# A change to a kernel

A Trainium2 kernel in raw Bass. Each change is traced through the code before it is run; then its result is given, and at the end why.

## The inputs

From the reference program:

~~~python
kernel_name = 'mk_seq_preln_d1_jaxref_r8_ef38d2'
~~~

The reference program's inputs, by name, type and shape:

~~~text
L0_attn_x: float32 [4, 512, 128]
L0_attn_Wq: float32 [128, 1024]
L0_attn_Wk: float32 [128, 1024]
L0_attn_Wv: float32 [128, 1024]
L0_attn_Wr: float32 [1024, 128]
L0_ffn_Wqkv: float32 [6, 128, 3072]
L0_ffn_q_scale: float32 [6, 64]
L0_ffn_k_scale: float32 [6, 64]
L0_ffn_Wo: float32 [6, 1024, 128]
L0_ffn_ln_g: float32 [6, 128]
L0_ffn_ln_b: float32 [6, 128]
L0_ffn_W1: float32 [6, 128, 682]
L0_ffn_b1: float32 [6, 682]
L0_ffn_W2: float32 [6, 341, 128]
L0_ffn_b2: float32 [6, 128]
~~~

## The kernel

This version passes the check below. Parts that the changes do not touch are left out, as marked.

~~~python
from contextlib import ExitStack
import concourse.bass as bass
from concourse import mybir
F32 = mybir.dt.float32
BF16 = mybir.dt.bfloat16
ALU = mybir.AluOpType
ACT = mybir.ActivationFunctionType
AX = mybir.AxisListType
P = 128
E = 128
HEADS = 16
DH = 64
INNER = HEADS * DH
PAIRS = HEADS // 2
BATCH = 4
SEQ = 512
TPB = SEQ // P
TILES = BATCH * TPB
DEPTH = 6
WIN = 32
GRP = 2 * WIN
SPAN = GRP + WIN
HG = 4
# ... lines 24 to 27 left out
PENALTY = -50.0
FORBID = -1e25
SCALE = 0.125
QK_SCALE = 8.0
LN_EPS = 1e-5
NORM2_EPS = 1e-24
UP_FIRST = 2
class Sig:
    def __init__(self, nc, ctx, name, per, owner, lag=1):
        self.sem = ctx.enter_context(nc.semaphore(name))
        self.per, self.owner, self.lag = per, owner, lag
    def at(self, unit, event=None):
        n = self.per - 1 if event is None else event
        return (unit + self.lag) * self.per + n + 1
def build(nc, x, wq, wk, wv, wr, wqkv, qscale, kscale, wo, lng, lnb, w1, b1, w2, b2, rot, out):
    pe, act, dve, pool, sp = nc.tensor, nc.scalar, nc.vector, nc.gpsimd, nc.sync
    with ExitStack() as keep:
        def sb(name, shape, dt=F32, ctx=keep):
            return ctx.enter_context(nc.sbuf_tensor(name, shape, dt))
        bank = [keep.enter_context(nc.psum_tensor(f'bank{i}', [P, 512], F32)) for i in range(8)]
        X = sb('X', [P, TILES, E])
        XM = sb('XM', [P, TILES, E])
        ident = sb('ident', [P, P])
        s_c = keep.enter_context(nc.semaphore('s_const'))
        passed = {}
        def settle(eng):
            k = str(eng.engine)
            if k not in passed:
                passed[k] = keep.enter_context(nc.semaphore(f'passed{len(passed)}'))
            eng.sem_inc(passed[k], 1)
        identb = sb('identb', [P, P], BF16)
        stats = sb('stats', [P, TPB, 6])
        mv = sb('mv', [P, TPB, 2])
        veps = sb('veps', [P, TPB])
        rstd = sb('rstd', [P, TPB])
        mhalf = sb('mhalf', [P, 64])
        def in_dma(engine, sem, dst, src):
            engine.dma_start(dst, src).then_inc(sem, 16)
        x_t = x.rearrange('b (t p) e -> p (b t) e', p=P)
        out_t = out.rearrange('b (t p) e -> p (b t) e', p=P)
        band = sb('band', [P, 2, HG, SPAN], BF16)
        XT = sb('XT', [P, SEQ + 1])
        XT2 = sb('XT2', [P, SEQ + 1])
        VN = [sb(f'VN{i}', [P, INNER]) for i in range(2)]
# ... lines 72 to 456 stand in the diff
            WQKV = sbl('WQKV', [P, 2, 3 * INNER])
            WO = sbl('WO', [P, 2, PAIRS, E])
            W1 = sbl('W1', [P, 2, 2 * FF])
            W2 = sbl('W2', [P, 2, len(FFC), E])
            QKS = sbl('QKS', [P, 2, 2, DH])
            B1 = sbl('B1', [P, 2, 2 * FF])
            B2 = sbl('B2', [P, 2, E])
            ROT = sbl('ROT', [P, 4, TPB, DH])
            RT = sbl('RT', [P, 4, TPB, DH])
# ... lines 466 to 487 left out
            s_i = ctx.enter_context(nc.semaphore('s_i'))
            s_m = ctx.enter_context(nc.semaphore('s_m'))
            s_w = ctx.enter_context(nc.semaphore('s_w'))
# ... lines 491 to 496 left out
            l_x_staged = sig('xs', 1, 'act')
# ... lines 498 to 1205 left out
            def dve_slot(s, t, last=False, with_ffn=True, first=False, after=False):
                ps, pt = (s, t - 1) if t else (s - 1, TPB - 1)
# ... lines 1208 to 1283 left out
            def pool_slot(s, t, last=False, with_ffn=True, first=False, after=False):
                ps, pt = (s, t - 1) if t else (s - 1, TPB - 1)
# ... lines 1286 to 1309 left out
            def dve_ln2(b):
                for t in range(TPB):
                    dve.bn_stats(stats[:, t, :], X[:, b * TPB + t, :]).then_inc(lst.sem, 1)
                dve.wait_ge(lst.sem, lst.at(b, TPB - 1))
                settle(dve)
                for t in range(TPB):
                    i = dve.bn_aggr(mv[:, t, :], stats[:, t, :])
# ... lines 1317 to 1319 left out
                dve.tensor_scalar(veps[:, :], mv[:, :, 1], LN_EPS, None, ALU.add).then_inc(lve.sem, 1)
                dve.wait_ge(lrs.sem, lrs.at(b))
                for t in range(TPB):
                    xt = X[:, b * TPB + t, :]
                    dve.tensor_scalar(xt, xt, mv[:, t, 0:1], rstd[:, t:t + 1], ALU.subtract, ALU.mult).then_inc(lx.sem, 1)
            def pool_ln2(b):
                pool.wait_ge(lve.sem, lve.at(b))
# ... lines 1327 to 1333 stand in the diff
                for c in range(6):
                    pe_front_chunk(0, 0, c)
                for t in range(TPB):
                    pe_slot(0, t, with_ffn=False, first=t == 0)
                with pe.Fori(0, STEPS - 2) as i:
                    for t in range(TPB):
                        pe_slot(1 + i, t)
                for t in range(TPB - 1):
                    pe_slot(STEPS - 1, t)
                pe_slot(STEPS - 1, TPB - 1, last=True)
# ... lines 1344 to 1350 stand in the diff
                act_front_x(0, 0)
                for c in range(6):
                    act_front_chunk(0, 0, c)
# ... lines 1354 to 1358 left out
                with act.Fori(0, STEPS - 2) as i:
# ... lines 1360 to 1366 left out
            def dve_layers_program():
                i = dve.tensor_copy(XM[:, :, :], X[:, :, :])
                i.then_inc(s_m, 1)
# ... lines 1370 to 1376 stand in the diff
                dve_front_x(0, 0)
                for k in range(2):
# ... lines 1379 to 1387 left out
                with dve.Fori(0, STEPS - 2) as i:
# ... lines 1389 to 1394 left out
                dve_ffn_alone(STEPS - 1)
            def pool_layers_program():
# ... lines 1397 to 1403 stand in the diff
                    for c in (2 * k, 2 * k + 1):
                        pool_front_products(0, 0, c)
# ... lines 1406 to 1410 left out
                with pool.Fori(0, STEPS - 2) as i:
# ... lines 1412 to 1418 left out
            def sp_layers_program():
                in_dma(sp, s_i, ROT[:, :, :, :], rot.rearrange('k (t p) d -> p k t d', p=P))
                in_dma(sp, s_i, LGB[0:DEPTH, :], lng)
                in_dma(sp, s_i, LGB[DEPTH:2 * DEPTH, :], lnb)
# ... lines 1423 to 1429 stand in the diff
                            sp_place_v(first + i, t)
                with sp.Fori(0, DEPTH - 1) as l:
                    for t in range(TPB + 1):
                        sp_place_v(l * BATCH + t // TPB, t % TPB)
                    sp.wait_ge(f_x_done.sem, f_x_done.at(l * BATCH - 1))
                    sp.wait_ge(l_cos_table.sem, l_cos_table.at(l * BATCH))
                    sp.wait_ge(s_w, (l + 1) * 16 * NW)
                    load_layer(sp, bass.ds(l + 1, 1), (l + 1) % 2, s_w)
                    for t in range(1, TPB):
                        sp_place_v(l * BATCH + 1, t)
                    steps_v(l * BATCH + 2, BATCH - 2)
                steps_v((DEPTH - 1) * BATCH, BATCH)
                sp.wait_ge(s_w, DEPTH * 16 * NW)
                sp.wait_ge(s_i, 48)
                for t in (TPB - 2, TPB - 1):
                    v_placed(sp, STEPS - 1, t)
            with nc.Block() as block:
                @block.tensor
                def _(pe_queue):
                    for s in [x for x in sigs if x.owner == 'pe']:
                        pe.sem_inc(s.sem, s.lag * s.per)
                    pe_layers_program()
                @block.scalar
                def _(act_queue):
                    for s in [x for x in sigs if x.owner == 'act']:
                        act.sem_inc(s.sem, s.lag * s.per)
                    act_layers_program()
                @block.vector
                def _(dve_queue):
                    for s in [x for x in sigs if x.owner == 'dve']:
                        dve.sem_inc(s.sem, s.lag * s.per)
                    dve_layers_program()
                @block.gpsimd
                def _(pool_queue):
                    for s in [x for x in sigs if x.owner == 'pool']:
                        pool.sem_inc(s.sem, s.lag * s.per)
                    pool_layers_program()
                @block.sync
                def _(sp_queue):
                    for s in [x for x in sigs if x.owner == 'sp']:
                        sp.sem_inc(s.sem, s.lag * s.per)
                    sp_layers_program()
        with ExitStack() as ctx:
            s_o = ctx.enter_context(nc.semaphore('s_o'))
            s_d = ctx.enter_context(nc.semaphore('s_d'))
            def dve_out_program():
                for b in range(BATCH):
                    r = slice(b * TPB, (b + 1) * TPB)
                    dve.tensor_tensor(XM[:, r, :], XM[:, r, :], X[:, r, :], ALU.add).then_inc(s_o, 1)
            def sp_out_program():
                for b in range(BATCH):
                    r = slice(b * TPB, (b + 1) * TPB)
                    sp.wait_ge(s_o, b + 1)
                    sp.dma_start(out_t[:, r, :], XM[:, r, :]).then_inc(s_d, 16)
                sp.wait_ge(s_d, 16 * BATCH)
            with nc.Block() as block:
                @block.tensor
                def _(pe_queue):
                    pass
                @block.scalar
                def _(act_queue):
                    pass
                @block.vector
                def _(dve_queue):
                    dve_out_program()
                @block.gpsimd
                def _(pool_queue):
                    pass
                @block.sync
                def _(sp_queue):
                    sp_out_program()
# ... lines 1501 to 1503 left out
def rotary_constants():
# ... lines 1505 to 1511 left out
    base = ((half + f(0.4 * DH)) / f(1.4 * DH)).astype(f)
    power = ((pos - SEQ // 2) / f(WIN // 2)).astype(f)
    scale = np.power(base[None, :].astype(np.float64), power[:, None])
    scale = np.concatenate([scale, scale], -1)
    sign = np.where(np.arange(DH) < DH // 2, -1.0, 1.0)
# ... lines 1517 to 1534 left out
~~~

## The check

Each version is built for the chip and then run in the instruction-level simulator with its race detector on. The run must end, and the outputs must be finite and agree with the reference within bounds. A version can fail by a data race, a semaphore race, a deadlock, NaN or inf, wrong values, a read of memory that it has not written, or a refusal by the build. The simulator fills memory that was never written with NaN and refuses most reads of bytes that still belong to an earlier tile.

## Change 1, to the kernel above

~~~diff
--- before.py
+++ after.py
@@ -72,385 +72,340 @@
         none = sb('none', [WIN, INNER])
         KZL = sb('KZL', [P, PAIRS, 2, WIN + SEQ])
         s_k = keep.enter_context(nc.semaphore('s_k'))
-        def clear_and_mask(eng):
-            eng.memset(KZL[:, :, :, :], 0.0).then_inc(s_k, 1)
-            eng.memset(XT[:, :], 0.0).then_inc(s_k, 1)
-            eng.memset(XT2[:, :], 0.0).then_inc(s_k, 1)
-            eng.memset(band[:, :, :, :], 0.0).then_inc(s_k, 1)
-            eng.memset(none[:, :], 0.0).then_inc(s_k, 1)
-            eng.memset(VN[1][:, :], 0.0).then_inc(s_k, 1)
-            eng.wait_ge(s_k, 6)
-            n = 6
-            for grp in range(2):
-                rows = slice(grp * GRP, (grp + 1) * GRP)
-                bm = band[rows, :, :, :].rearrange('p k h j -> p (k h) j')
-                for base, sign in ((0, 1), (WIN, -1)):
-                    eng.affine_select(out=bm, in_=bm, compare_op=ALU.is_ge, fill=FORBID, base=base, pattern=[[0, 2 * HG], [sign, SPAN]], channel_multiplier=-sign).then_inc(s_k, 1)
-                    n += 1
-                    eng.wait_ge(s_k, n)
-            eng.memset(band[0:GRP, 0, :, 0:WIN], FORBID).then_inc(s_k, 1)
+        UNITS = BATCH * PAIRS
+        STEPS1 = UNITS * TPB
+        AHEAD = 3
+        FAR = 3.0e38
+        def since(n):
+            return max(n, 0)
         with ExitStack() as ctx:
             def sbl(name, shape, dt=F32):
                 return sb(name, shape, dt, ctx)
+            def event(name):
+                return ctx.enter_context(nc.semaphore(name))
             W0 = sbl('W0', [P, 3, INNER])
             WR = sbl('WR', [P, PAIRS, E])
             XNT = sbl('XNT', [P, BATCH * SEQ])
             XN0 = sbl('XN0', [P, TPB, E])
-            WP = [sbl(f'WP{i}', [P, 3, P]) for i in range(2)]
-            XNS = [sbl(f'XNS{i}', [P, SEQ]) for i in range(2)]
             QT = [sbl(f'QT{i}', [P, SEQ]) for i in range(2)]
-            KZ = [sbl(f'KZ{i}', [P, 2, SEQ]) for i in range(2)]
-            V = [sbl(f'V{i}', [P, TPB, P]) for i in range(2)]
-            PR = [sbl(f'PR{i}', [P, SEQ]) for i in range(2)]
+            KT = [sbl(f'KT{i}', [P, SEQ]) for i in range(2)]
+            V = [sbl(f'V{i}', [P, TPB, P]) for i in range(3)]
+            PR = [[sbl(f'PR{i}{e}', [P, SEQ]) for e in range(2)] for i in range(4)]
             PTS = [[sbl(f'PTS{i}{e}', [P, TPB, SEQ]) for e in range(2)] for i in range(2)]
             OT = sbl('OT', [P, SEQ])
-            NM = sbl('NM', [P, 8])
-            RS = sbl('RS', [P, 8])
-            RI = sbl('RI', [P, 8])
-            causal = sbl('causal', [P, SEQ], BF16)
-            s_in = ctx.enter_context(nc.semaphore('s_x'))
-            s_w0 = ctx.enter_context(nc.semaphore('s_w0'))
-            ln_stats_done = Sig(nc, ctx, 'lnst', 5, 'dve')
-            ln_var_done = Sig(nc, ctx, 'lnve', 1, 'dve')
-            ln_rstd_done = Sig(nc, ctx, 'lnrs', 1, 'pool')
-            ln_scaled = Sig(nc, ctx, 'lnxn', 4, 'dve')
-            ln_turned = Sig(nc, ctx, 'lntr', 1, 'pe')
-            ln_kept = Sig(nc, ctx, 'lnev', 1, 'act')
-            def pe_ln_program():
-                with pe.Fori(0, BATCH) as b:
-                    pe.wait_ge(s_c, 9)
-                    pe.wait_ge(ln_scaled.sem, ln_scaled.at(b))
-                    pe.wait_ge(ln_kept.sem, ln_kept.at(b - 1))
-                    for t in range(TPB):
-                        i = pe.transpose(bank[7][:, t * P:(t + 1) * P], XN0[:, t, :], ident[:, :])
-                    i.then_inc(ln_turned.sem, 1)
-            def act_ln_program():
-                with act.Fori(0, BATCH) as b:
-                    act.wait_ge(ln_turned.sem, ln_turned.at(b))
-                    act.activation(XNT[:, bass.ds(b * SEQ, SEQ)], bank[7][:, :], ACT.Copy).then_inc(ln_kept.sem, 1)
-            def dve_ln_program():
-                with dve.Fori(0, BATCH) as b:
-                    dve.wait_ge(s_in, 32)
-                    for t in range(TPB):
-                        dve.bn_stats(stats[:, t, :], X[:, b * TPB + t, :]).then_inc(ln_stats_done.sem, 1)
-                    for t in range(TPB):
-                        dve.wait_ge(ln_stats_done.sem, ln_stats_done.at(b, t))
-                        settle(dve)
-                        i = dve.bn_aggr(mv[:, t, :], stats[:, t, :])
-                    i.then_inc(ln_stats_done.sem, 1)
-                    dve.wait_ge(ln_stats_done.sem, ln_stats_done.at(b))
-                    dve.wait_ge(ln_rstd_done.sem, ln_rstd_done.at(b - 1))
-                    dve.tensor_scalar(veps[:, :], mv[:, :, 1], LN_EPS, None, ALU.add).then_inc(ln_var_done.sem, 1)
-                    dve.wait_ge(ln_rstd_done.sem, ln_rstd_done.at(b))
-                    dve.wait_ge(ln_turned.sem, ln_turned.at(b - 1))
-                    for t in range(TPB):
-                        dve.tensor_scalar(XN0[:, t, :], X[:, b * TPB + t, :], mv[:, t, 0:1], rstd[:, t:t + 1], ALU.subtract, ALU.mult).then_inc(ln_scaled.sem, 1)
-            def pool_ln_program():
+            NM = sbl('NM', [P, 4, 2])
+            RS = sbl('RS', [P, 4, 2])
+            RI = sbl('RI', [P, 4, 2])
+            causal = sbl('causal', [P, SEQ + 3 * P])
+            s_x = [event(f's_x{b}') for b in range(BATCH)]
+            s_wqkv = [event(f's_w{i}') for i in range(3)]
+            s_wr = event('s_wr')
+            s_own = event('ln_stats')
+            s_var = event('ln_var')
+            s_rstd = event('ln_rstd')
+            s_xn = event('ln_scaled')
+            s_xt = event('ln_turned')
+            s_xnt = event('ln_kept')
+            s_q = event('q_done')
+            s_kd = event('k_done')
+            s_v = event('v_done')
+            s_qkept = event('q_kept')
+            s_kkept = event('k_kept')
+            s_vkept = event('v_kept')
+            s_s = event('scores_done')
+            s_max = event('max_done')
+            s_exp = event('exp_done')
+            s_recip = event('recip_done')
+            s_norm = event('probs_normed')
+            s_turn = event('probs_turned')
+            s_pt = [event(f'probs_kept{e}') for e in range(2)]
+            s_av = event('values_done')
+            s_okept = event('values_kept')
+            s_y = event('out_done')
+            s_res = event('residual_added')
+            def pe_ln_turn(b):
+                pe.wait_ge(s_xn, TPB * (b + 1))
+                if b:
+                    pe.wait_ge(s_vkept, PAIRS * (b - 1) + 7)
+                else:
+                    pe.wait_ge(s_c, 7)
+                for t in range(TPB):
+                    i = pe.transpose(bank[7][:, t * P:(t + 1) * P], XN0[:, t, :], ident[:, :])
+                i.then_inc(s_xt, 1)
+            def pe_project_q(u):
+                b, p = divmod(u, PAIRS)
+                if p == 0:
+                    pe.wait_ge(s_xnt, b + 1)
+                if u == 0:
+                    pe.wait_ge(s_wqkv[0], 16)
+                pe.wait_ge(s_okept, since(u - 2))
+                pe.matmul(bank[6][:, :], W0[:, 0, p * P:(p + 1) * P], XNT[:, b * SEQ:(b + 1) * SEQ], start=True, stop=True).then_inc(s_q, 1)
+            def pe_project_k(u):
+                b, p = divmod(u, PAIRS)
+                if u == 0:
+                    pe.wait_ge(s_wqkv[1], 16)
+                if u >= 3:
+                    pe.wait_ge(s_res, u - 2)
+                else:
+                    pe.wait_ge(s_vkept, u)
+                pe.matmul(bank[7][:, :], W0[:, 1, p * P:(p + 1) * P], XNT[:, b * SEQ:(b + 1) * SEQ], start=True, stop=True).then_inc(s_kd, 1)
+            def pe_project_v(u):
+                b, p = divmod(u, PAIRS)
+                if u == 0:
+                    pe.wait_ge(s_wqkv[2], 16)
+                pe.wait_ge(s_kkept, u + 1)
+                for t in range(TPB):
+                    i = pe.matmul(bank[7][:, t * P:(t + 1) * P], XNT[:, b * SEQ + t * P:b * SEQ + (t + 1) * P], W0[:, 2, p * P:(p + 1) * P], start=True, stop=True)
+                i.then_inc(s_v, 1)
+            def pe_scores(g):
+                u, j = divmod(g, TPB)
+                if j == 0:
+                    pe.wait_ge(s_qkept, u + 1)
+                    pe.wait_ge(s_kkept, u + 1)
+                pe.wait_ge(s_max, since(2 * g - 2))
+                for e in range(2):
+                    h = slice(e * DH, (e + 1) * DH)
+                    pe.matmul(bank[2 * (g % 2) + e][:, :], QT[u % 2][h, j * P:(j + 1) * P], KT[u % 2][h, :], start=True, stop=True).then_inc(s_s, 1)
+            def pe_turn(g):
+                for e in range(2):
+                    pe.wait_ge(s_norm, 2 * g + e + 1)
+                    pe.wait_ge(s_pt[e], g)
+                    for k in range(TPB):
+                        i = pe.transpose(bank[4 + e][:, k * P:(k + 1) * P], PR[g % 4][e][:, k * P:(k + 1) * P], ident[:, :])
+                    i.then_inc(s_turn, 1)
+            def pe_values(u, k):
+                if k == 0:
+                    pe.wait_ge(s_vkept, u + 1)
+                    pe.wait_ge(s_pt[0], TPB * (u + 1))
+                    pe.wait_ge(s_pt[1], TPB * (u + 1))
+                    pe.wait_ge(s_qkept, min(u + 3, UNITS))
+                for e in range(2):
+                    i = pe.matmul(bank[6][e * DH:(e + 1) * DH, :], V[u % 3][:, k, e * DH:(e + 1) * DH], PTS[u % 2][e][:, k, :], start=k == 0, stop=k == TPB - 1)
+                if k == TPB - 1:
+                    i.then_inc(s_av, 1)
+            def pe_project_out(u):
+                if u == 0:
+                    pe.wait_ge(s_wr, 16)
+                pe.wait_ge(s_okept, u + 1)
+                pe.wait_ge(s_vkept, min(u + 3, UNITS))
+                if u % PAIRS == 4 and u < UNITS - PAIRS:
+                    pe.wait_ge(s_xnt, u // PAIRS + 2)
+                for t in range(TPB):
+                    i = pe.matmul(bank[7][:, t * P:(t + 1) * P], OT[:, t * P:(t + 1) * P], WR[:, u % PAIRS, :], start=True, stop=True)
+                i.then_inc(s_y, 1)
+            def pe_dense_program():
+                pe_ln_turn(0)
+                for g in range(-5, STEPS1 + TPB):
+                    u, j = divmod(g, TPB)
+                    if 0 <= g + AHEAD < STEPS1:
+                        pe_scores(g + AHEAD)
+                    if 0 <= g < STEPS1:
+                        pe_turn(g)
+                    if j == 0:
+                        if u + 1 < UNITS:
+                            pe_project_k(u + 1)
+                        if u >= 1:
+                            pe_values(u - 1, 0)
+                    if j == 1:
+                        if u + 1 < UNITS:
+                            pe_project_v(u + 1)
+                        if u >= 1:
+                            pe_values(u - 1, 1)
+                    if j == 2:
+                        if u >= 1:
+                            pe_values(u - 1, 2)
+                            pe_values(u - 1, 3)
+                        if 0 <= u < UNITS - PAIRS and u % PAIRS == 5:
+                            pe_ln_turn(u // PAIRS + 1)
+                    if j == 3:
+                        if u >= 1:
+                            pe_project_out(u - 1)
+                        if u + 2 < UNITS:
+                            pe_project_q(u + 2)
+            def act_ln_keep(b):
+                act.wait_ge(s_xt, b + 1)
+                act.activation(XNT[:, b * SEQ:(b + 1) * SEQ], bank[7][:, :], ACT.Copy).then_inc(s_xnt, 1)
+            def act_keep_q(u):
+                act.wait_ge(s_q, u + 1)
+                act.wait_ge(s_s, since(8 * (u - 1)))
+                act.activation(QT[u % 2][:, :], bank[6][:, :], ACT.Copy).then_inc(s_qkept, 1)
+            def act_keep_v(u):
+                act.wait_ge(s_v, u + 1)
+                act.wait_ge(s_av, since(u - 2))
+                act.activation(V[u % 3][:, :, :], bank[7][:, :].rearrange('p (t d) -> p t d', t=TPB), ACT.Copy).then_inc(s_vkept, 1)
+            def act_keep_values(u):
+                act.wait_ge(s_av, u + 1)
+                act.wait_ge(s_y, u)
+                act.activation(OT[:, :], bank[6][:, :], ACT.Copy).then_inc(s_okept, 1)
+            def act_keep_probs(g):
+                u, j = divmod(g, TPB)
+                act.wait_ge(s_turn, 2 * g + 2)
+                act.wait_ge(s_av, since(u - 1))
+                act.activation(PTS[u % 2][1][:, :, j * P:(j + 1) * P], bank[5][:, :].rearrange('p (k q) -> p k q', k=TPB), ACT.Copy).then_inc(s_pt[1], 1)
+            def act_exp(g, e):
+                act.wait_ge(s_max, 2 * g + e + 1)
+                act.activation(PR[g % 4][e][:, :], PR[g % 4][e][:, :], ACT.Exp, bias=NM[:, g % 4, e:e + 1], scale=-1.0, accum_out=RS[:, g % 4, e:e + 1]).then_inc(s_exp, 1)
+            def act_dense_program():
+                act_ln_keep(0)
+                for g in range(-5, STEPS1 + TPB):
+                    u, j = divmod(g, TPB)
+                    if j == 0 and u + 1 < UNITS:
+                        act_keep_q(u + 1)
+                    if j == 2 and u + 1 < UNITS:
+                        act_keep_v(u + 1)
+                    if j == 3:
+                        if u >= 1:
+                            act_keep_values(u - 1)
+                        if 0 <= u < UNITS - PAIRS and u % PAIRS == 5:
+                            act_ln_keep(u // PAIRS + 1)
+                    if 0 <= g < STEPS1:
+                        act_keep_probs(g)
+                    if 0 <= g + AHEAD < STEPS1:
+                        act_exp(g + AHEAD, 0)
+                        act_exp(g + AHEAD, 1)
+            def dve_ln_stats(b):
+                dve.wait_ge(s_x[b], 16)
+                for t in range(TPB):
+                    dve.bn_stats(stats[:, t, :], X[:, b * TPB + t, :]).then_inc(s_own, 1)
+            def dve_ln_var(b):
+                dve.wait_ge(s_own, 5 * b + 4)
+                for t in range(TPB):
+                    i = dve.bn_aggr(mv[:, t, :], stats[:, t, :])
+                i.then_inc(s_own, 1)
+                dve.wait_ge(s_own, 5 * b + 5)
+                dve.tensor_scalar(veps[:, :], mv[:, :, 1], LN_EPS, None, ALU.add).then_inc(s_var, 1)
+            def dve_ln_scale(b, t):
+                dve.wait_ge(s_rstd, b + 1)
+                dve.wait_ge(s_xt, b)
+                dve.tensor_scalar(XN0[:, t, :], X[:, b * TPB + t, :], mv[:, t, 0:1], rstd[:, t:t + 1], ALU.subtract, ALU.mult).then_inc(s_xn, 1)
+            def dve_keep_k(u):
+                dve.wait_ge(s_kd, u + 1)
+                dve.wait_ge(s_s, since(8 * (u - 1)))
+                dve.tensor_scalar(KT[u % 2][:, :], bank[7][:, :], SCALE, None, ALU.mult).then_inc(s_kkept, 1)
+            def dve_mask_max(g, e):
+                j = g % TPB
+                if g == 0 and e == 0:
+                    dve.wait_ge(s_c, 7)
+                dve.wait_ge(s_s, 2 * g + e + 1)
+                dve.wait_ge(s_turn, since(2 * (g - 4) + e + 1))
+                dve.tensor_tensor_reduce(out=PR[g % 4][e][:, :], in0=bank[2 * (g % 2) + e][:, :], in1=causal[:, 3 * P - j * P:3 * P - j * P + SEQ], scale=-1.0, scalar=FAR, op0=ALU.add, op1=ALU.min, accum_out=NM[:, g % 4, e:e + 1]).then_inc(s_max, 1)
+            def dve_reciprocal(g):
+                dve.wait_ge(s_exp, 2 * g + 2)
+                dve.wait_ge(s_norm, since(2 * (g - 4) + 2))
+                dve.reciprocal(RI[:, g % 4, :], RS[:, g % 4, :]).then_inc(s_recip, 1)
+            def dve_keep_probs(g):
+                u, j = divmod(g, TPB)
+                dve.wait_ge(s_turn, 2 * g + 1)
+                dve.wait_ge(s_av, since(u - 1))
+                dve.tensor_copy(PTS[u % 2][0][:, :, j * P:(j + 1) * P], bank[4][:, :].rearrange('p (k q) -> p k q', k=TPB)).then_inc(s_pt[0], 1)
+            def dve_residual(u):
+                b = u // PAIRS
+                dve.wait_ge(s_y, u + 1)
+                dve.wait_ge(s_res, u)
+                xb = X[:, b * TPB:(b + 1) * TPB, :]
+                dve.tensor_tensor(xb, xb, bank[7][:, :].rearrange('p (t e) -> p t e', t=TPB), ALU.add).then_inc(s_res, 1)
+            def dve_dense_program():
+                dve_ln_stats(0)
+                dve_ln_var(0)
+                for t in range(TPB):
+                    dve_ln_scale(0, t)
+                for g in range(-5, STEPS1 + TPB + 1):
+                    u, j = divmod(g, TPB)
+                    if j == 0 and u >= 2:
+                        dve_residual(u - 2)
+                    if 0 <= g + AHEAD < STEPS1:
+                        dve_mask_max(g + AHEAD, 0)
+                    if 0 <= g + AHEAD - 1 < STEPS1:
+                        dve_reciprocal(g + AHEAD - 1)
+                    if 0 <= g + AHEAD < STEPS1:
+                        dve_mask_max(g + AHEAD, 1)
+                    if 0 <= g < STEPS1:
+                        dve_keep_probs(g)
+                    if j == 0 and u + 1 < UNITS:
+                        dve_keep_k(u + 1)
+                    if 0 <= u < UNITS - PAIRS:
+                        b, p = divmod(u, PAIRS)
+                        if p == 1 and j == 1:
+                            dve_ln_stats(b + 1)
+                        if p == 1 and j == 3:
+                            dve_ln_var(b + 1)
+                        if p in (3, 4) and j in (1, 3):
+                            dve_ln_scale(b + 1, 2 * (p - 3) + j // 2)
+            def pool_constants():
                 pool.memset(ident[:, :], 0.0).then_inc(s_c, 1)
                 pool.memset(identb[:, :], 0.0).then_inc(s_c, 1)
                 pool.memset(causal[:, :], 0.0).then_inc(s_c, 1)
                 pool.memset(mhalf[:, :], -0.5).then_inc(s_c, 1)
-                for i in range(2):
-                    pool.memset(KZ[i][:, :, :], 0.0).then_inc(s_c, 1)
-                pool.wait_ge(s_c, 6)
+                pool.wait_ge(s_c, 4)
                 for m in (ident, identb):
                     pool.affine_select(out=m[:, :], in_=m[:, :], compare_op=ALU.not_equal, fill=1.0, base=0, pattern=[[-1, P]], channel_multiplier=1).then_inc(s_c, 1)
-                pool.affine_select(out=causal[:, :], in_=causal[:, :], compare_op=ALU.is_ge, fill=PENALTY, base=0, pattern=[[-1, SEQ]], channel_multiplier=1).then_inc(s_c, 1)
-                with pool.Fori(0, BATCH) as b:
-                    pool.wait_ge(s_c, 9)
-                    pool.wait_ge(ln_var_done.sem, ln_var_done.at(b))
-                    pool.tensor_tensor(rstd[:, :], veps[:, :], mhalf[:, 0:TPB], ALU.pow).then_inc(ln_rstd_done.sem, 1)
-            def sp_ln_program():
-                for i in range(2):
-                    in_dma(sp, s_in, X[:, 8 * i:8 * i + 8, :], x_t[:, 8 * i:8 * i + 8, :])
+                pool.affine_select(out=causal[:, :], in_=causal[:, :], compare_op=ALU.is_ge, fill=PENALTY, base=3 * P, pattern=[[-1, SEQ + 3 * P]], channel_multiplier=1).then_inc(s_c, 1)
+            def pool_ln_rstd(b):
+                pool.wait_ge(s_var, b + 1)
+                pool.tensor_tensor(rstd[:, :], veps[:, :], mhalf[:, 0:TPB], ALU.pow).then_inc(s_rstd, 1)
+            def pool_normalise(g, e):
+                pool.wait_ge(s_recip, g + 1)
+                pool.tensor_scalar(PR[g % 4][e][:, :], PR[g % 4][e][:, :], RI[:, g % 4, e:e + 1], 1.0, ALU.mult, ALU.mult).then_inc(s_norm, 1)
+            def pool_clear(i, g):
+                if i < PAIRS:
+                    pool.memset(KZL[:, i, :, :], 0.0).then_inc(s_k, 1)
+                if i == PAIRS:
+                    pool.memset(XT[:, :], 0.0).then_inc(s_k, 1)
+                    pool.memset(XT2[:, :], 0.0).then_inc(s_k, 1)
+                if i == PAIRS + 1:
+                    pool.memset(band[:, :, :, :], 0.0).then_inc(s_k, 1)
+                if i == PAIRS + 2:
+                    pool.memset(none[:, :], 0.0).then_inc(s_k, 1)
+                if i == PAIRS + 3:
+                    pool.memset(VN[1][:, :], 0.0).then_inc(s_k, 1)
+                if i >= PAIRS + 4 and i < PAIRS + 8:
+                    grp, m = divmod(i - PAIRS - 4, 2)
+                    base, sign = ((0, 1), (WIN, -1))[m]
+                    bm = band[grp * GRP:(grp + 1) * GRP, :, :, :].rearrange('p k h j -> p (k h) j')
+                    pool.wait_ge(s_k, i + 1)
+                    pool.wait_ge(s_norm, 2 * (g + AHEAD))
+                    pool.affine_select(out=bm, in_=bm, compare_op=ALU.is_ge, fill=FORBID, base=base, pattern=[[0, 2 * HG], [sign, SPAN]], channel_multiplier=-sign).then_inc(s_k, 1)
+                    pool.wait_ge(s_k, i + 2)
+                if i == PAIRS + 8:
+                    pool.wait_ge(s_norm, 2 * (g + AHEAD))
+                    pool.memset(band[0:GRP, 0, :, 0:WIN], FORBID).then_inc(s_k, 1)
+                    pool.wait_ge(s_k, i + 2)
+            def pool_dense_program():
+                pool_constants()
+                pool_ln_rstd(0)
+                for g in range(-2, STEPS1):
+                    u, j = divmod(g, TPB)
+                    if 0 <= g + AHEAD - 1 < STEPS1:
+                        pool_normalise(g + AHEAD - 1, 0)
+                        pool_normalise(g + AHEAD - 1, 1)
+                    if 0 <= u < UNITS - PAIRS and u % PAIRS == 2 and j == 0:
+                        pool_ln_rstd(u // PAIRS + 1)
+                    if g >= 16:
+                        pool_clear((g - 16) // 2 if g % 2 == 0 else 99, g)
+            def sp_dense_program():
+                in_dma(sp, s_x[0], X[:, 0:TPB, :], x_t[:, 0:TPB, :])
                 for i, w in enumerate((wq, wk, wv)):
-                    in_dma(sp, s_w0, W0[:, i, :], w)
-                in_dma(sp, s_w0, WR[:, :, :], wr.rearrange('(c p) e -> p c e', p=P))
-                sp.wait_ge(s_w0, 64)
+                    in_dma(sp, s_wqkv[i], W0[:, i, :], w)
+                in_dma(sp, s_x[1], X[:, TPB:2 * TPB, :], x_t[:, TPB:2 * TPB, :])
+                in_dma(sp, s_wr, WR[:, :, :], wr.rearrange('(c p) e -> p c e', p=P))
+                for b in range(2, BATCH):
+                    in_dma(sp, s_x[b], X[:, b * TPB:(b + 1) * TPB, :], x_t[:, b * TPB:(b + 1) * TPB, :])
             with nc.Block() as block:
                 @block.tensor
                 def _(pe_queue):
-                    for s in [x for x in (ln_stats_done, ln_var_done, ln_rstd_done, ln_scaled, ln_turned, ln_kept) if x.owner == 'pe']:
-                        pe.sem_inc(s.sem, s.lag * s.per)
-                    pe_ln_program()
+                    pe_dense_program()
                 @block.scalar
                 def _(act_queue):
-                    for s in [x for x in (ln_stats_done, ln_var_done, ln_rstd_done, ln_scaled, ln_turned, ln_kept) if x.owner == 'act']:
-                        act.sem_inc(s.sem, s.lag * s.per)
-                    act_ln_program()
+                    act_dense_program()
                 @block.vector
                 def _(dve_queue):
-                    for s in [x for x in (ln_stats_done, ln_var_done, ln_rstd_done, ln_scaled, ln_turned, ln_kept) if x.owner == 'dve']:
-                        dve.sem_inc(s.sem, s.lag * s.per)
-                    dve_ln_program()
+                    dve_dense_program()
                 @block.gpsimd
                 def _(pool_queue):
-                    for s in [x for x in (ln_stats_done, ln_var_done, ln_rstd_done, ln_scaled, ln_turned, ln_kept) if x.owner == 'pool']:
-                        pool.sem_inc(s.sem, s.lag * s.per)
-                    pool_ln_program()
+                    pool_dense_program()
                 @block.sync
                 def _(sp_queue):
-                    for s in [x for x in (ln_stats_done, ln_var_done, ln_rstd_done, ln_scaled, ln_turned, ln_kept) if x.owner == 'sp']:
-                        sp.sem_inc(s.sem, s.lag * s.per)
-                    sp_ln_program()
-            NJ = 2 * TPB
-            pair_staged = Sig(nc, ctx, 'wps', 2, 'pool')
-            pair_projected = Sig(nc, ctx, 'pj', 3, 'pe')
-            pair_out_act = Sig(nc, ctx, 'pja', 3, 'act')
-            pair_out_dve = Sig(nc, ctx, 'pjd', 1, 'dve')
-            score_done = Sig(nc, ctx, 'sc', NJ, 'pe', 2)
-            max_done = Sig(nc, ctx, 'nm', NJ, 'dve')
-            exp_done = Sig(nc, ctx, 'ex', NJ, 'act')
-            recip_done = Sig(nc, ctx, 'ri', NJ, 'dve')
-            probs_normed = Sig(nc, ctx, 'pn', NJ, 'dve')
-            probs_turned = Sig(nc, ctx, 'pt', NJ, 'pe')
-            probs_kept = [Sig(nc, ctx, f'ptc{e}', TPB, own) for e, own in enumerate(('dve', 'act'))]
-            values_done = Sig(nc, ctx, 'av', 1, 'pe', 2)
-            values_out = Sig(nc, ctx, 'ov', 1, 'act')
-            projected_out = Sig(nc, ctx, 'yy', 1, 'pe')
-            residual_added = Sig(nc, ctx, 'xa', 1, 'dve')
-            sigs0 = (pair_staged, pair_projected, pair_out_act, pair_out_dve, score_done, max_done, exp_done, recip_done, probs_normed, probs_turned, *probs_kept, values_done, values_out, projected_out, residual_added)
-            def pool_stage(u, par):
-                pool.wait_ge(pair_projected.sem, pair_projected.at(u - 1))
-                w = pool.tensor_copy(WP[par][:, :, :], W0[:, :, bass.ds(u % PAIRS * P, P)])
-                w.then_inc(pair_staged.sem, 1)
-                pool.tensor_copy(XNS[par][:, :], XNT[:, bass.ds(u // PAIRS * SEQ, SEQ)]).then_inc(pair_staged.sem, 1)
-            def pe_project(u, par, c):
-                pb = bank[c % 2]
-                pe.wait_ge(pair_staged.sem, pair_staged.at(u))
-                if c == 0:
-                    pe.wait_ge(pair_out_act.sem, pair_out_act.at(u - 1, 2))
-                    pe.matmul(pb[:, :], WP[par][:, 0, :], XNS[par][:, :], start=True, stop=True).then_inc(pair_projected.sem, 1)
-                if c == 1:
-                    pe.wait_ge(pair_out_act.sem, pair_out_act.at(u - 1, 1))
-                    pe.wait_ge(pair_out_dve.sem, pair_out_dve.at(u - 1))
-                    pe.matmul(pb[:, :], WP[par][:, 1, :], XNS[par][:, :], start=True, stop=True).then_inc(pair_projected.sem, 1)
-                if c == 2:
-                    pe.wait_ge(pair_out_act.sem, pair_out_act.at(u, 0))
-                    for t in range(TPB):
-                        i = pe.matmul(pb[:, t * P:(t + 1) * P], XNS[par][:, t * P:(t + 1) * P], WP[par][:, 2, :], start=True, stop=True)
-                    i.then_inc(pair_projected.sem, 1)
-            def act_project(u, par, c):
-                pb = bank[c % 2]
-                act.wait_ge(pair_projected.sem, pair_projected.at(u, c))
-                if c == 0:
-                    act.wait_ge(score_done.sem, score_done.at(u - 2))
-                    act.activation(QT[par][:, :], pb[:, :], ACT.Copy).then_inc(pair_out_act.sem, 1)
-                if c == 1:
-                    act.activation(KZ[par][DH:P, 1, :], pb[DH:P, :], ACT.Copy, scale=SCALE).then_inc(pair_out_act.sem, 1)
-                if c == 2:
-                    act.wait_ge(values_done.sem, values_done.at(u - 2))
-                    act.activation(V[par][:, :, :], pb[:, :].rearrange('p (t d) -> p t d', t=TPB), ACT.Copy).then_inc(pair_out_act.sem, 1)
-            def dve_project(u, par, c):
-                pb = bank[c % 2]
-                if c == 1:
-                    dve.wait_ge(pair_projected.sem, pair_projected.at(u, 1))
-                    dve.wait_ge(score_done.sem, score_done.at(u - 2))
-                    dve.tensor_scalar(KZ[par][0:DH, 0, :], pb[0:DH, :], SCALE, None, ALU.mult).then_inc(pair_out_dve.sem, 1)
-            def pe_scores(u, par, j):
-                qt, e = divmod(j, 2)
-                sbk = bank[2 + j % 2]
-                pe.wait_ge(pair_out_act.sem, pair_out_act.at(u, 1))
-                pe.wait_ge(pair_out_dve.sem, pair_out_dve.at(u))
-                if j >= 2:
-                    pe.wait_ge(exp_done.sem, exp_done.at(u, j - 2))
-                else:
-                    pe.wait_ge(exp_done.sem, exp_done.at(u - 1, NJ - 2 + j))
-                pe.matmul(sbk[:, :], QT[par][:, qt * P:(qt + 1) * P], KZ[par][:, e, :], start=True, stop=False, skip_group_check=True)
-                pe.matmul(sbk[:, qt * P:SEQ], identb[:, :], causal[:, 0:SEQ - qt * P], start=False, stop=True, skip_group_check=True).then_inc(score_done.sem, 1)
-            def act_softmax(u, par, j):
-                sbk = bank[2 + j % 2]
-                act.wait_ge(max_done.sem, max_done.at(u, j))
-                act.wait_ge(recip_done.sem, recip_done.at(u - 1, j))
-                if j >= 2:
-                    act.wait_ge(probs_turned.sem, probs_turned.at(u, j - 2))
-                else:
-                    act.wait_ge(probs_turned.sem, probs_turned.at(u - 1, NJ - 2 + j))
-                act.activation(PR[j % 2][:, :], sbk[:, :], ACT.Exp, bias=NM[:, j:j + 1], accum_out=RS[:, j:j + 1]).then_inc(exp_done.sem, 1)
-            def dve_softmax(u, par, j):
-                sbk = bank[2 + j % 2]
-                dve.wait_ge(score_done.sem, score_done.at(u, j))
-                dve.wait_ge(exp_done.sem, exp_done.at(u - 1, j))
-                dve.tensor_reduce(NM[:, j:j + 1], sbk[:, :], AX.X, ALU.max, negate=True).then_inc(max_done.sem, 1)
-            def dve_normalise(u, par, j):
-                dve.wait_ge(exp_done.sem, exp_done.at(u, j))
-                dve.wait_ge(probs_normed.sem, probs_normed.at(u - 1, j))
-                dve.reciprocal(RI[:, j:j + 1], RS[:, j:j + 1]).then_inc(recip_done.sem, 1)
-                dve.wait_ge(recip_done.sem, recip_done.at(u, j))
-                dve.tensor_scalar(PR[j % 2][:, :], PR[j % 2][:, :], RI[:, j:j + 1], None, ALU.mult).then_inc(probs_normed.sem, 1)
-            def pe_transpose_p(u, par, j):
-                qt, e = divmod(j, 2)
-                tb = bank[4 + j % 2]
-                pe.wait_ge(probs_normed.sem, probs_normed.at(u, j))
-                if qt:
-                    pe.wait_ge(probs_kept[e].sem, probs_kept[e].at(u, qt - 1))
-                else:
-                    pe.wait_ge(probs_kept[e].sem, probs_kept[e].at(u - 1))
-                for k in range(TPB):
-                    i = pe.transpose(tb[:, k * P:(k + 1) * P], PR[j % 2][:, k * P:(k + 1) * P], ident[:, :])
-                i.then_inc(probs_turned.sem, 1)
-            def act_transpose_p(u, par, j):
-                qt, e = divmod(j, 2)
-                tb = bank[4 + j % 2]
-                if e == 1:
-                    act.wait_ge(probs_turned.sem, probs_turned.at(u, j))
-                    act.wait_ge(values_done.sem, values_done.at(u - 2))
-                    dst = PTS[par][e][:, :, qt * P:(qt + 1) * P]
-                    src = tb[:, :].rearrange('p (k q) -> p k q', k=TPB)
-                    (act.tensor_copy(dst, src) if e == 0 else act.activation(dst, src, ACT.Copy)).then_inc(probs_kept[e].sem, 1)
-            def dve_transpose_p(u, par, j):
-                qt, e = divmod(j, 2)
-                tb = bank[4 + j % 2]
-                if e == 0:
-                    dve.wait_ge(probs_turned.sem, probs_turned.at(u, j))
-                    dve.wait_ge(values_done.sem, values_done.at(u - 2))
-                    dst = PTS[par][e][:, :, qt * P:(qt + 1) * P]
-                    src = tb[:, :].rearrange('p (k q) -> p k q', k=TPB)
-                    (dve.tensor_copy(dst, src) if e == 0 else dve.activation(dst, src, ACT.Copy)).then_inc(probs_kept[e].sem, 1)
-            def pe_times_v(u, par, k):
-                if k == 0:
-                    pe.wait_ge(pair_out_act.sem, pair_out_act.at(u, 2))
-                    for e in range(2):
-                        pe.wait_ge(probs_kept[e].sem, probs_kept[e].at(u))
-                    pe.wait_ge(values_out.sem, values_out.at(u - 1))
-                for e in range(2):
-                    i = pe.matmul(bank[6][e * DH:(e + 1) * DH, :], V[par][:, k, e * DH:(e + 1) * DH], PTS[par][e][:, k, :], start=k == 0, stop=k == TPB - 1)
-                if k == TPB - 1:
-                    i.then_inc(values_done.sem, 1)
-            def act_times_v(u, par, k):
-                if k == TPB - 1:
-                    act.wait_ge(values_done.sem, values_done.at(u))
-                    act.wait_ge(projected_out.sem, projected_out.at(u - 1))
-                    act.activation(OT[:, :], bank[6][:, :], ACT.Copy).then_inc(values_out.sem, 1)
-            def pe_project_out(u, par):
-                pe.wait_ge(values_out.sem, values_out.at(u))
-                pe.wait_ge(residual_added.sem, residual_added.at(u - 1))
-                for t in range(TPB):
-                    i = pe.matmul(bank[7][:, t * P:(t + 1) * P], OT[:, t * P:(t + 1) * P], WR[:, u % PAIRS, :], start=True, stop=True)
-                i.then_inc(projected_out.sem, 1)
-            def dve_project_out(u, par):
-                dve.wait_ge(projected_out.sem, projected_out.at(u))
-                dve.wait_ge(residual_added.sem, residual_added.at(u - 1))
-                l_x_staged = X[:, bass.ds(u // PAIRS * TPB, TPB), :]
-                dve.tensor_tensor(l_x_staged, l_x_staged, bank[7][:, :].rearrange('p (t e) -> p t e', t=TPB), ALU.add).then_inc(residual_added.sem, 1)
-            def pe_head(u, par, j):
-                pe_scores(u, par, j)
-            def act_head(u, par, j):
-                act_softmax(u, par, j)
-            def dve_head(u, par, j):
-                dve_softmax(u, par, j)
-            def pe_pair(u, par, prev=True, nxt=True):
-                for j in range(NJ):
-                    ahead = (u, par, j + 2) if j + 2 < NJ else (u + 1, 1 - par, j + 2 - NJ)
-                    if nxt or j + 2 < NJ:
-                        pe_head(*ahead)
-                    pe_transpose_p(u, par, j)
-                    if prev and j < TPB:
-                        pe_times_v(u - 1, 1 - par, j)
-                    if nxt and j in (3, 4, 5):
-                        pe_project(u + 1, 1 - par, j - 3)
-                    if prev and j == 6:
-                        pe_project_out(u - 1, 1 - par)
-            def act_pair(u, par, prev=True, nxt=True):
-                for j in range(NJ):
-                    ahead = (u, par, j + 2) if j + 2 < NJ else (u + 1, 1 - par, j + 2 - NJ)
-                    if nxt or j + 2 < NJ:
-                        act_head(*ahead)
-                    act_transpose_p(u, par, j)
-                    if prev and j < TPB:
-                        act_times_v(u - 1, 1 - par, j)
-                    if nxt and j in (3, 4, 5):
-                        act_project(u + 1, 1 - par, j - 3)
-            def dve_pair(u, par, prev=True, nxt=True):
-                for j in range(NJ):
-                    ahead = (u, par, j + 2) if j + 2 < NJ else (u + 1, 1 - par, j + 2 - NJ)
-                    if nxt or j + 2 < NJ:
-                        dve_head(*ahead)
-                    dve_transpose_p(u, par, j)
-                    if nxt or j + 2 < NJ:
-                        dve_normalise(*ahead)
-                    if nxt and j in (3, 4, 5):
-                        dve_project(u + 1, 1 - par, j - 3)
-                    if prev and j == 6:
-                        dve_project_out(u - 1, 1 - par)
-            def pool_pair(u, par, prev=True, nxt=True):
-                if nxt:
-                    pool_stage(u + 1, 1 - par)
-            def pe_attn_program():
-                for c in range(3):
-                    pe_project(0, 0, c)
-                for j in range(2):
-                    pe_head(0, 0, j)
-                last = BATCH * PAIRS - 1
-                pe_pair(0, 0, prev=False)
-                with pe.Fori(0, last // 2) as v:
-                    for i in (1, 2):
-                        pe_pair(2 * v + i, i % 2)
-                pe_pair(last, last % 2, nxt=False)
-                for k in range(TPB):
-                    pe_times_v(last, last % 2, k)
-                pe_project_out(last, last % 2)
-            def act_attn_program():
-                for c in range(3):
-                    act_project(0, 0, c)
-                for j in range(2):
-                    act_head(0, 0, j)
-                last = BATCH * PAIRS - 1
-                act_pair(0, 0, prev=False)
-                with act.Fori(0, last // 2) as v:
-                    for i in (1, 2):
-                        act_pair(2 * v + i, i % 2)
-                act_pair(last, last % 2, nxt=False)
-                for k in range(TPB):
-                    act_times_v(last, last % 2, k)
-            def dve_attn_program():
-                for c in range(3):
-                    dve_project(0, 0, c)
-                for j in range(2):
-                    dve_head(0, 0, j)
-                    dve_normalise(0, 0, j)
-                last = BATCH * PAIRS - 1
-                dve_pair(0, 0, prev=False)
-                with dve.Fori(0, last // 2) as v:
-                    for i in (1, 2):
-                        dve_pair(2 * v + i, i % 2)
-                dve_pair(last, last % 2, nxt=False)
-                dve_project_out(last, last % 2)
-            def pool_attn_program():
-                pool_stage(0, 0)
-                clear_and_mask(pool)
-                last = BATCH * PAIRS - 1
-                pool_pair(0, 0, prev=False)
-                with pool.Fori(0, last // 2) as v:
-                    for i in (1, 2):
-                        pool_pair(2 * v + i, i % 2)
-                pool_pair(last, last % 2, nxt=False)
-            with nc.Block() as block:
-                @block.tensor
-                def _(pe_queue):
-                    for s in [x for x in sigs0 if x.owner == 'pe']:
-                        pe.sem_inc(s.sem, s.lag * s.per)
-                    pe_attn_program()
-                @block.scalar
-                def _(act_queue):
-                    for s in [x for x in sigs0 if x.owner == 'act']:
-                        act.sem_inc(s.sem, s.lag * s.per)
-                    act_attn_program()
-                @block.vector
-                def _(dve_queue):
-                    for s in [x for x in sigs0 if x.owner == 'dve']:
-                        dve.sem_inc(s.sem, s.lag * s.per)
-                    dve_attn_program()
-                @block.gpsimd
-                def _(pool_queue):
-                    for s in [x for x in sigs0 if x.owner == 'pool']:
-                        pool.sem_inc(s.sem, s.lag * s.per)
-                    pool_attn_program()
-                @block.sync
-                def _(sp_queue):
-                    for s in [x for x in sigs0 if x.owner == 'sp']:
-                        sp.sem_inc(s.sem, s.lag * s.per)
-                    pass
+                    sp_dense_program()
         with ExitStack() as ctx:
             def sbl(name, shape, dt=F32):
                 return sb(name, shape, dt, ctx)
@@ -1327,7 +1282,7 @@
                 pool.wait_ge(lx.sem, lx.at(b - 1))
                 pool.tensor_tensor(rstd[:, :], veps[:, :], mhalf[:, 0:TPB], ALU.pow).then_inc(lrs.sem, 1)
             def pe_layers_program():
-                pe.wait_ge(s_k, 11)
+                pe.wait_ge(s_k, 18)
                 pe.wait_ge(s_i, 48)
                 pe_ln_gains()
                 pe_front_x(0, 0)
@@ -1344,7 +1299,7 @@
                 pe_slot(STEPS, 0, after=True)
                 pe_ffn_alone(STEPS - 1)
             def act_layers_program():
-                act.wait_ge(s_k, 11)
+                act.wait_ge(s_k, 18)
                 act.wait_ge(s_i, 48)
                 act_ln_gains()
                 act_stage_x(0, 0)
@@ -1370,7 +1325,7 @@
                 dve.wait_ge(s_m, 1)
                 with dve.Fori(0, BATCH) as b:
                     dve_ln2(b)
-                dve.wait_ge(s_k, 11)
+                dve.wait_ge(s_k, 18)
                 dve.wait_ge(s_i, 48)
                 dve_ln_gains()
                 dve_rotary_tables(0)
@@ -1397,7 +1352,7 @@
                 with pool.Fori(0, BATCH) as b:
                     pool_ln2(b)
                 pool.wait_ge(lx.sem, lx.at(BATCH - 1))
-                pool.wait_ge(s_k, 11)
+                pool.wait_ge(s_k, 18)
                 pool.wait_ge(s_i, 48)
                 pool_rotary_tables(0)
                 for k in range(2):
@@ -1423,7 +1378,7 @@
                 for i in range(2):
                     sp.sem_inc(s_v[i], 48)
                 load_layer(sp, 0, 0, s_w)
-                sp.wait_ge(s_k, 11)
+                sp.wait_ge(s_k, 18)
                 def steps_v(first, n):
                     with sp.Fori(0, n) as i:
                         for t in range(TPB):
~~~

### Trace

1. Diff inventory, in order.
   - Hunk 1a removes `clear_and_mask` (11 increments of `s_k`) and adds UNITS=32, STEPS1=128, AHEAD=3.
   - 1b drops `WP`, `XNS` and `KZ`. It adds `KT`, makes `V` three deep and `PR` 4x2, and changes the shapes of `NM/RS/RI`. `causal` becomes F32 with 896 columns.
   - 1c replaces the Sig objects by plain semaphores.
   - 1d gives new unrolled programs: PE (banks 0-3 scores, 4-5 turns, 6 q and values, 7 k, v, LN turn and out), ACT, DVE, Pool and SP.
   - 1e spreads the clears over Pool slots.
   - Hunks 2-6 change `wait_ge(s_k, 11)` to 18 on five engines.

2. Space. Per-partition growth is KT 4096 + V 2048 + PR 12288 + causal 2560, minus WP 3072, XNS 4096 and KZ 8192: 5632 bytes. The printed tensors live in this scope come to roughly 166 KiB or less, under the usable 208 KiB that the Trainium skill (SBUF) gives.

3. Does `s_k` reach 18? i=0..7 give 8, i=8 gives 2 (10), i=9,10,11 bring 13. At i=12 the wait is 13, then 14. i=13, 14 and 15 bring 17, and i=16 brings 18 with `wait_ge(s_k, 18)`. i=16 falls at g=48, below 128. `wait_ge(s_norm, 2*(g+3))` follows normalise(g+2), whose two increments make exactly 2(g+3). The constants match.

4. `s_c`: four memsets and three selects make 7, and the printed waits ask for 7. `mhalf` is covered by Pool's own wait for 4, `ident` and `causal` by the 7. Any later wait on `s_c` is in left-out lines.

5. Mask and arithmetic. The slice starts at 3P-jP, so column k tests jP+p-k >= 0, the causal rule. Negated scores with a minimum give NM = -max, and `scale=-1.0` in Exp restores s-max. The sign chain is consistent.

6. LN chain. `dve_ln_var(b)` waits 5b+4, then 5b+5; only the last `bn_aggr` increments, and VectorE is FIFO. `rstd` for b+1 is written after `s_var` b+2, issued behind every `dve_ln_scale(b)`. XN0 reuse waits `s_xt` at b. `pe_ln_turn(1)` at u=5, j=2 waits `s_xn` 8 (scales finish at u=4, j=3) and `s_vkept` 7, meaning V(6), projected one slot before. The printed order closes all of these.

7. Startup. g=-5 gives q(0); g=-4 gives k(0), kept by DVE at g=-4, with q(0) kept by ACT. At g=-3, scores(0) needs `s_qkept` 1 and `s_kkept` 1, then v(0). At g=-1, q(1) overwrites bank 6 after scores(0) already waited for q(0)'s copy. No cycle appears here.

8. Slots. Scores(g) reuse a bank after `s_max` 2g-2, both reads of g-2. PR[g%4] is rewritten after `s_turn` 2(g-4)+e+1. RI waits `s_norm`. RS is rewritten by exp(g) after max(g), behind reciprocal(g-4) on DVE. KT and QT wait 8(u-1) scores; V[u%3] waits `s_av` u-2; PTS waits u-1. Each count names the last reader.

9. Bank 6. values(u,0) waits `s_qkept` u+3, so q(u+2) is copied out; q(u+2) waits `s_okept` u, so values(u-1) are copied out. At u=31, `min(34, 32)` is 32, all q copies. The two column halves of the values lie in different quadrants. Closed, last trip included.

10. Bank 7, middle trip u=10. PE at j=0 runs k(11) after `s_res` 9, which is residual(8). v(11) follows after `s_kkept` 12. `project_out(9)` at j=3 waits `s_vkept` 12, V(11). Thus the residual read of unit 8 is protected only through the wait in `pe_project_k`. With an LN turn at u=5, project_out(4) also waits `s_xnt` 2.

11. Is that protection present on the last trips? `pe_project_k(u + 1)` is issued only for u+1 < 32. At u=31 (g=124..127) and u=32 (g=128..131) there is none. The last wait on `s_res` by PE is in k(31) at g=120: 29, so residual(28).

12. First unprotected pair: project_out(30) at g=127 writes bank 7; residual(29) reads it in DVE slot 124. PE at g=127 first runs `pe_turn(127)`, waiting `s_norm` 256. That needs `s_recip` 128 from reciprocal(127), issued in DVE slot 125, behind residual(29). The same turn waits `s_pt[0]` 127, from DVE slot 126. VectorE is strict FIFO, so this pair is ordered indirectly.

13. Second pair: project_out(31) at g=131, u=32, writes bank 7; residual(30) reads bank 7 in DVE slot 128. The waits of PE after project_out(30) are: values(31,0) with `s_vkept` 32, `s_pt[0]` 128, `s_pt[1]` 128, `s_qkept` 32; then `s_okept` 32 and `s_vkept` 32. There are no turns or scores, since g >= 128.

14. Does one of these come from behind residual(30)? `s_pt[0]` 128 comes from `dve_keep_probs(127)` in DVE slot 127, ahead of `dve_residual(30)`. `s_okept` 32 comes from ACT after `s_av` 32 and `s_y` 31, both PE increments. ACT's last Exp and probability copies depend on DVE events no later than slot 127. `s_norm` ends at 256, from DVE slot 125. No edge leads from residual(30) to PE.

15. The reverse edge is absent too: residual(30) waits `s_y` 31, which project_out(30) posts, and `s_res` 30. So `dve.tensor_tensor(xb, xb, bank[7]...)` for unit 30 and the four matmuls of unit 31 touch the same bank and all quadrants unordered. The Trainium skill (PSUM) asks for a semaphore guard by bank and quadrant. The values(31) matmuls and an ACT copy lie between, so time usually separates them; time is not an order.

16. Tail. DVE's range ends at 132, where u=33, j=0 performs residual(31) after `s_y` 32. The four X loads are each waited by DVE, and the weight loads by PE. No missing count or deadlock shows.

17. Forecast: the startup, rings and counts hold, and bank 6 is closed by its `min` waits. The missing order is on bank 7 between residual(30) and project_out(31), on every schedule without an ordering edge, which a race detector should report. No earlier certain failure was found; the remaining doubt is whether the detector judges by order or by overlap in time.

Verdict before the run: it fails with a data race (chance of passing: 17 in 100).

### Result

The version failed with a data race.

~~~text
PsumBankConflict: PSUM bank conflict (core 0): PE WRITE(bank7) and the earlier DVE READ(bank7) both use PSUM bank 7, partitions 0-31, and nothing orders them: the earlier instruction is DVE instruction #883 and engine PE is only synchronized with DVE instructions through #882.
Prior Instruction I-5952 : DVE TensorTensor wait:S[residual_added]>=30 out=[dt.float32@X_set+1536:[[2048, 128], [1, 512]]] in=[dt.float32@X_set+1536:[[2048, 128], [1, 512]], dt.float32@bank7_set:[[512, 128], [1, 512]]] op=AluOpType.add  update:S[residual_added]++1
Current Instruction I-2931 :  PE Matmult wait:S[v_kept]>=32 out=[dt.float32@bank7_set:[[512, 128], [1, 128]]] in=[dt.float32@WR_set+896:[[1024, 128], [1, 128]], dt.float32@OT_set:[[512, 128], [1, 128]]] start_tensor_calc=True stop_tensor_calc=True tile_size=(128, 128) tile_position=(0, 0) 
~~~

## Trying a fix

Steps 11 to 14 found this: DVE's bank 7 read waiting for `residual_added` 30 is residual(30), #883; PE, at project_out(31), is ordered only through #882. `pe_project_out` must itself wait for residual(u-1), `s_res` u, covering every unit, last ones included.

~~~diff
--- before.py
+++ after.py
@@ -189,4 +189,5 @@
                 pe.wait_ge(s_okept, u + 1)
                 pe.wait_ge(s_vkept, min(u + 3, UNITS))
+                pe.wait_ge(s_res, u)
                 if u % PAIRS == 4 and u < UNITS - PAIRS:
                     pe.wait_ge(s_xnt, u // PAIRS + 2)
~~~

At u=31 the wait asks for 31, which residual(30) posts after `s_y` 31, so no cycle arises. Residual(31) needs `s_y` 32, posted after the wait, so its increment is ordered too. For u from 1 to 29, k(u+2) already waits for the same count. The risk left is a second fault in the layers after this block, such as a left-out wait on `s_c`; that weighs less than the clear closure. Chance of passing: 86 in 100.

The patched version passed the check.

The run confirms that the added `pe.wait_ge(s_res, u)` cures the race and that no later fault fails the check; the patched version was not run on a chip. It changes order only at u=31: other units already had it, u=30 through `pe_turn(127)`. It gives up the overlap of residual(30) with project_out(31), which was the fault, and nothing of the change. The doubt about a left-out wait on `s_c` was a guess that did not come true.

## Why change 1 failed

The deciding rule is that two engines must be ordered on one PSUM bank and quadrant. It comes from the message and the Trainium skill (PSUM), which says that an overlap raises a hardware error and corrupts reads. Before the change, `pe_project_out` carried its own `pe.wait_ge(residual_added.sem, residual_added.at(u - 1))`. Whether a chip would overlap the two accesses is not run.

The trace in hindsight. The forecast was right, and steps 13 to 15 decided it. The result settles the doubt of step 17: the checker says "nothing orders them" and so judges by synchronisation. In step 10, "protected only through the wait in `pe_project_k`" holds against the write of k(11), but not against project_out(9): by the argument of step 12, `pe_turn(43)` waits for `s_norm` 88, which needs reciprocal(43) from DVE slot 41, behind residual(8) in slot 40. The `s_kkept` 12 for which v(11) waits is posted by DVE behind residual(8) too. The verdict stands, since by u=32 the turns and the k and v projections have all ended. "time usually separates them" in step 15 is a guess about timing that no run shows.

To carry over. When a rewrite drops a stage's own wait before reusing a PSUM bank and relies on other stages' waits, check the last trips, where those stages are no longer issued, for an edge from the last reader.
